# A change to a kernel

A Trainium2 kernel in raw Bass. Each change is traced through the code before it is run; then its result is given, and at the end why.

## The inputs

From the reference program:

~~~python
kernel_name = 'mk_decoder_preln_d1_seqx_r2_4d5424'
~~~

The reference program's inputs, by name, type and shape:

~~~text
x: float32 [4, 1024, 512]
ctx_1024: float32 [4, 64, 512]
L0_attn_W_qkv: float32 [512, 3072]
L0_attn_W_out: float32 [1024, 512]
L0_xattn_Wq: float32 [512, 512]
L0_xattn_Wk: float32 [512, 512]
L0_xattn_Wv: float32 [512, 512]
L0_xattn_Wo: float32 [512, 512]
L0_xattn_bo: float32 [512]
L0_xattn_Wbeta: float32 [16, 512]
L0_xattn_bbeta: float32 [16]
L0_xattn_Walpha: float32 [16, 512]
L0_xattn_balpha: float32 [16]
L0_xattn_gq: float32 [32]
L0_xattn_bq: float32 [32]
L0_xattn_gk: float32 [32]
L0_xattn_bk: float32 [32]
L0_ffn_router_w: float32 [512, 8]
L0_ffn_router_b: float32 [8]
L0_ffn_we_gate: float32 [8, 512, 512]
L0_ffn_we_up: float32 [8, 512, 512]
L0_ffn_we_down: float32 [8, 512, 512]
~~~

## The kernel

This version passes the check below. Parts that the changes do not touch are left out, as marked.

~~~python
from contextlib import ExitStack
import concourse.bass as bass
from concourse import mybir
import numpy as np
F32 = mybir.dt.float32
F32R = mybir.dt.float32r
BF16 = mybir.dt.bfloat16
I32 = mybir.dt.int32
U32 = mybir.dt.uint32
ALU = mybir.AluOpType
ACT = mybir.ActivationFunctionType
AXX = mybir.AxisListType.X
P = 128
B, T, D = 4, 1024, 512
TOK = B * T
NT = TOK // P
ET = D // P
H, HD = 16, 64
SCALE = HD ** -0.5
assert SCALE == 0.125
GH = 4
G = H // GH
QT = T // P
GW = 3 * GH * HD
WCOLS = ET * GW
XH, XD = 16, 32
TC = 64
CT = B * TC // P
NE = 8
BLK = 256
REG = TOK + BLK
NBLK = (2 * TOK) // BLK + NE - 1
NTAB = NBLK + 3
EPS = 1e-5
EPS_NORM = 1e-12
HW = D + 4
# ... lines 37 to 39 left out
def program(nc, io):
    dram = {}
    def scratch(name, shape, dt):
        dram[name] = nc.dram_tensor("scr_" + name, shape, dt).ap()
        return dram[name]
    scratch("xnT", (B, D, T), F32)
    scratch("kc", (B * TC, D), F32)
    scratch("vc", (B * TC, D), F32)
    scratch("ba", (2 * XH, B * TC), F32)
    scratch("mem", (B, XH, XD, XD), F32)
    scratch("attT", (NT, P, 8 * P), F32)
    scratch("rinv", (B * QT, 2, 8 * P), F32)
    scratch("hs", (NE * REG + BLK, HW), F32)
    with ExitStack() as keep:
        early = {
            "xT": keep.enter_context(nc.sbuf_tensor("early_xT", [P, 2, ET, T], F32R)),
            "wq": keep.enter_context(nc.sbuf_tensor("early_wq", [P, 2, ET, 2 * P], F32R)),
            "wv": keep.enter_context(nc.sbuf_tensor("early_wv", [P, 2, ET, GH * HD], F32R)),
            "stage": keep.enter_context(nc.sbuf_tensor("early_stage", [P, 3, ET * D], F32)),
# ... lines 59 to 64 stand in the diff
                "v2": first.enter_context(nc.sbuf_tensor("scan_v", [P, TC, XD // 2], F32)),
                "ab": first.enter_context(nc.sbuf_tensor("scan_ab", [P, 2, TC], F32)),
# ... lines 67 to 82 stand in the diff
    def __enter__(self):
        return self
    def __exit__(self, *a):
        self.ctx.__exit__(*a)
        if a[0] is None:
            self.nc.clear_and_free_semaphores(self.sems)
            self.nc.all_engine_barrier()
    def sb(self, name, shape, dt=F32):
        return self.ctx.enter_context(self.nc.sbuf_tensor(self.name + name, shape, dt))
    def ps(self, name, shape, dt=F32):
        return self.ctx.enter_context(self.nc.psum_tensor(self.name + name, shape, dt))
    def sem(self, name):
        self.sems.append(self.nc.alloc_semaphore(self.name + name))
        return self.sems[-1]
def wait_alone(eng, sem, value, counter):
    eng.wait_ge(sem, value)
    eng.sem_inc(counter, 1)
class Chain:
    def __init__(self, eng, sem, base=0, counter=None):
        self.eng, self.sem, self.base, self.n, self.counter = eng, sem, base, 0, counter
# ... lines 103 to 106 left out
    def sync(self):
        if self.counter is None:
            self.eng.wait_ge(self.sem, self.base + self.n)
        else:
            wait_alone(self.eng, self.sem, self.base + self.n, self.counter)
# ... lines 112 to 114 left out
def context_phase(nc, io, dram, scan, early):
    with Room(nc, "c_") as rm:
        xT, wq, wv, ident = early["xT"], early["wq"], early["wv"], early["ident"]
        cos, sin = early["stage"][:, 1, 0:T], early["stage"][:, 1, T:2 * T]
        keys = scan["keys"][:, :].rearrange("p (c d) -> p c d", c=CT)
# ... lines 120 to 128 left out
        ctx = rm.sb("ctx", [P, CT, D])
# ... lines 130 to 144 left out
        s_x = [rm.sem(f"x{i}") for i in range(QT)]
        s_raw = [rm.sem(f"raw{i}") for i in range(2)]
        s_whi = rm.sem("whi")
        s_wlo = rm.sem("wlo")
        s_bn = rm.sem("bn")
        s_mv = rm.sem("mv")
        s_sd = rm.sem("sd")
        s_rstd = rm.sem("rstd")
        s_xn = rm.sem("xn")
        s_xt = rm.sem("xt")
# ... lines 155 to 157 left out
        s_ctx = rm.sem("ctx")
# ... lines 159 to 162 left out
        s_tab = rm.sem("tab")
# ... lines 164 to 177 left out
        block = rm.ctx.enter_context(nc.Block())
        @block.sync
        def _(sp):
            def load_x(t):
                sp.dma_start(xt[:, t, :], io["x"][t * P:(t + 1) * P, :]).then_inc(s_x[t], 16)
            def weights(dst, src, sem):
                sp.dma_start(dst[:, :, :], io[src].rearrange("(e p) n -> p e n", p=P)).then_inc(sem, 16)
            load_x(0)
            sp.dma_start(ident[:, :], io["ident"]).then_inc(s_id, 16)
            load_x(1)
            sp.dma_start(ctx[:, :, :], io["ctx"].rearrange("(t p) d -> p t d", p=P)).then_inc(s_ctx, 16)
            load_x(2)
            weights(wvc, "wvT", s_wvc)
            load_x(3)
            weights(wg, "wgT", s_wg)
            sp.dma_start(gb[:, :], io["gbias"].partition_broadcast(P)).then_inc(s_wg, 16)
            load_x(4)
            weights(wk, "wkT", s_wk)
            for t in range(5, QT):
                load_x(t)
            sp.dma_start(cos, io["cos"]).then_inc(s_cs, 16)
            sp.dma_start(sin, io["sin"]).then_inc(s_cs, 16)
            for c in range(CT):
                sp.wait_ge(s_v, c + 1)
                sp.dma_start(dram["vc"][c * P:(c + 1) * P, :], vn[:, c, :]).then_inc(s_out, 16)
            sp.wait_ge(s_gc, CT)
            sp.dma_start(dram["ba"][:, :], gT[:, :]).then_inc(s_out, 16)
            sp.wait_ge(s_out, 16 * (CT + 1))
        @block.gpsimd
        def _(gp):
            gp.memset(eps[:, :], EPS).then_inc(s_eps, 1)
            gp.memset(scl[0:64, :], SCALE).then_inc(s_eps, 1)
            gp.wait_ge(s_eps, 2)
            gp.memset(scl[64:P, :], 1.0).then_inc(s_eps, 1)
            gp.wait_ge(s_ctx, 16)
            gp.dma_start(raw[:, 0, :], io["wqk"][0]).then_inc(s_raw[0], 16)
            gp.dma_start(raw[:, 1, :], io["wv"][0]).then_inc(s_raw[1], 16)
            for i, w in enumerate((wq, wv)):
                gp.wait_ge(s_whi, i + 1)
                gp.tensor_tensor(w[:, 1, :, :].rearrange("p e n -> p (e n)"), raw[:, i, :],
                                 w[:, 0, :, :].rearrange("p e n -> p (e n)").bitcast(F32),
                                 ALU.subtract).then_inc(s_wlo, 1)
        @block.scalar
        def _(act):
# ... lines 222 to 272 left out
        def _(pe):
            def turn_x(t):
# ... lines 275 to 280 left out
                mm.then_inc(s_xt, 1)
# ... lines 282 to 329 left out
        @block.vector
        def _(dve):
            ch = Chain(dve, s_dve)
            def stats(t):
                dve.wait_ge(s_x[t], 16)
                dve.bn_stats(bst[:, :], xt[:, t, :]).then_inc(s_bn, 1)
                dve.wait_ge(s_bn, t + 1)
                dve.bn_aggr(mv[:, t % 2, :], bst[:, :]).then_inc(s_mv, 1)
                dve.wait_ge(s_mv, t + 1)
            def normalise(t):
                dve.wait_ge(s_sd, t + 1)
                dve.reciprocal(rstd[:, t % 2:t % 2 + 1], sd[:, t % 2:t % 2 + 1]).then_inc(s_rstd, 1)
                dve.wait_ge(s_rstd, t + 1)
                if t >= 2:
                    dve.wait_ge(s_xt, t - 1)
                dve.tensor_scalar(xn[:, t % 2, :], xt[:, t, :], mv[:, t % 2, 0:1],
                                  rstd[:, t % 2:t % 2 + 1], ALU.subtract, ALU.mult).then_inc(s_xn, 1)
            def low(t):
                dve.wait_ge(s_xhi, t + 1)
                cols = slice(t * P, (t + 1) * P)
                dve.tensor_tensor(xT[:, 1, :, cols], pX[t % 2][:, :].rearrange("p (e t) -> p e t", e=ET),
                                  xT[:, 0, :, cols].bitcast(F32), ALU.subtract).then_inc(s_xlo, 1)
            stats(0)
            for t in range(QT):
                if t + 1 < QT:
                    stats(t + 1)
                normalise(t)
                if t:
                    low(t - 1)
                if t == 4:
                    for c in range(CT):
                        dve.wait_ge(s_G, c + 1)
                        dve.tensor_tensor(gt[:, c, :], (pG, pV[1])[c][:, 0:2 * XH], gb[:, :], ALU.add).then_inc(s_g1, 1)
            for c in range(CT):
                dve.wait_ge(s_g2, c + 1)
# ... lines 365 to 372 stand in the diff
        cos, sin = stage[:, 1, 0:T], stage[:, 1, T:2 * T]
        tmp = stage[:, 2, :].rearrange("p (c r n) -> p c r n", c=2, r=2)
        part = rm.sb("part", [P, 2, 512])
        xt = rm.sb("xt", [P, 2, ET, P])
        bst = rm.sb("bst", [P, 6])
        mv = rm.sb("mv", [P, 2])
        nw = rm.sb("nw", [P, 5])
        rot = early["rot"]
# ... lines 381 to 391 left out
        ident = early["ident"]
        mask = rm.sb("mask", [P, T], BF16)
        M, sp1 = (scan["keys"][:, k * D:(k + 1) * D].rearrange("p (i j) -> p i j", j=XD) for k in range(2))
        coef = rm.sb("coef", [P, XD // 2])
        keys, sq = scan["keys"], xt[:, :, :, :].rearrange("p a e t -> p (a e t)")
# ... lines 397 to 399 left out
        S = [rm.ps(f"S{i}", [P, T // (1 + i)]) for i in range(2)]
        PT = [rm.ps(f"PT{i}", [P, 512]) for i in range(2)]
        O = rm.ps("O", [P, 512])
        Z = [rm.ps(f"Z{i}", [P, 512]) for i in range(2)]
        s_const = rm.sem("const")
        s_key = rm.sem("key")
        s_kvar = rm.sem("kvar")
        s_ksd = rm.sem("ksd")
        s_kn = rm.sem("kn")
        s_kst = rm.sem("kst")
        s_k2 = rm.sem("k2")
        s_pool = rm.sem("pool")
        s_sc = rm.sem("sc")
        s_mem = rm.sem("mem")
        s_load = [rm.sem(f"load{i}") for i in range(2)]
        s_xload = [rm.sem(f"xload{i}") for i in range(2)]
        s_high = rm.sem("high")
        s_wlow = rm.sem("wlow")
        s_xlow = rm.sem("xlow")
        s_zfull = rm.sem("zfull")
        s_zfree = rm.sem("zfree")
        s_rm = rm.sem("rm")
        s_radd = rm.sem("radd")
        s_rhi = rm.sem("rhi")
        s_rot = rm.sem("rot")
        s_vhi = rm.sem("vhi")
        s_stack = [rm.sem(f"stack{i}") for i in range(2)]
        s_sfull = rm.sem("sfull")
        s_nb = rm.sem("nb")
        s_exp = rm.sem("exp")
# ... lines 430 to 435 left out
        s_ofree = rm.sem("ofree")
        s_ost = [rm.sem(f"ost{i}") for i in range(4)]
        s_rst = rm.sem("rst")
        s_sumT = rm.sem("sumT")
        s_sums = rm.sem("sums")
        s_wm = [rm.sem(f"wm{k}") for k in range(6)]
        s_wmhi = rm.sem("wmhi")
        s_wmlo = rm.sem("wmlo")
# ... lines 444 to 446 left out
        s_flo = rm.sem("flo")
        s_scan = rm.sem("scan")
        s_x = [rm.sem(f"x{i}") for i in range(2)]
        s_bn = rm.sem("bn")
        s_mv = rm.sem("mv")
        s_rstd = rm.sem("rstd")
        s_xn = rm.sem("xn")
        s_xt = rm.sem("xt")
        s_xs = rm.sem("xs")
        s_xst = [rm.sem(f"xst{i}") for i in range(2)]
        NG = B * G
        U = NG * GH * QT
        GU = GH * QT
        NPAIR = U // 2
# ... lines 461 to 576 left out
                return xT[:, 0, e, cols], xT[:, 1, e, cols]
            w = wq if p[0] == "wq" else wv
            return (w[:, 0, :, :].rearrange("p e n -> p (e n)"), w[:, 1, :, :].rearrange("p e n -> p (e n)"))
        def x_rows(z):
            return (z[1] // (G * GH // 2)) if z[0] == "q" else z[1] // G
        def x_piece(p):
# ... lines 583 to 591 stand in the diff
                i, sl = hg // 2, hg % 2
                if hg >= 2:
                    sp.wait_ge(s_sfull, QT * (hg - 1))
                for r in range(4):
                    if r == 0:
                        sp.wait_ge(s_rhi, 4 * (i + 1))
                    if r == 2:
                        sp.wait_ge(s_rot, 4 * (i + 1))
# ... lines 600 to 606 left out
            def store(k):
# ... lines 608 to 610 left out
                sp.wait_ge(s_ofree, k + 1)
                sp.dma_start(dram["attT"][t:t + 2, o * HD:(o + 1) * HD, f * P:(f + 1) * P]
                             .rearrange("a d t -> d a t"),
                             ot[:, k % 4, :].rearrange("d (a t) -> d a t", a=2)).then_inc(s_ost[k % 4], 16)
            def store_sums(b):
                sp.wait_ge(s_sums, b + 1)
                sp.dma_start(dram["rinv"][b * QT:(b + 1) * QT, :, :].rearrange("q a (f p) -> (q a f) p", p=P),
                             rT[:, :]).then_inc(s_rst, 16)
            def fetch_tile(m):
                if m >= 2:
                    sp.wait_ge(s_xst[m % 2], 32 * (m // 2))
                if m >= QT and m % QT < 2:
                    sp.wait_ge(s_xlow, xcount[("x", m // QT, 0)])
                sp.dma_start(xt[:, m % 2, :, :].rearrange("p e t -> p (e t)"), io["x"][T + m * P:T + (m + 1) * P, :]).then_inc(s_x[m % 2], 16)
            def store_tile(m, a):
                b, t = m // QT + 1, m % QT
                sp.wait_ge(s_xs, 2 * m + a + 1)
                sp.dma_start(dram["xnT"][b:b + 1, a * 2 * P:(a + 1) * 2 * P, t * P:(t + 1) * P]
                             .rearrange("o (e p) t -> p (o e) t", p=P), xt[:, m % 2, 2 * a:2 * a + 2, :]).then_inc(s_xst[m % 2], 16)
            def load_piece(b):
                for i in range(2):
                    sp.wait_ge(s_xst[i], 16 * QT * b)
                sp.dma_start(source(("x", b, 0)), x_piece(("x", b, 0))).then_inc(s_xload[0], 16)
            for half in range(2):
                for b in range(B):
# ... lines 636 to 639 left out
                    sp.dma_start(scan["v2"][dst, :, :], v[:, half]).then_inc(s_scan, 16)
                    for a in range(2):
                        sp.dma_start(scan["ab"][dst, a, :], dram["ba"][a * XH:(a + 1) * XH, rows]
                                     ).then_inc(s_scan, 16)
            stack(0)
            stack(1)
            sp.wait_ge(s_kn, 1)
            sp.dma_start(dram["kc"].rearrange("(c p) d -> p c d", p=P),
                         keys[:, :].rearrange("p (c d) -> p c d", c=CT)).then_inc(s_kst, 16)
            fetch_tile(0)
            sp.wait_ge(s_kst, 16)
            for half in range(2):
                for b in range(B):
                    p0 = half * B * XH + b * XH
                    sp.dma_start(scan["k2"][p0:p0 + XH, :, :],
                                 dram["kc"][b * TC:(b + 1) * TC, :].rearrange("t (h j) -> h t j", h=XH)
                                 ).then_inc(s_k2, 16)
            def load_front(j):
                i = NG * GH // 2 - 1
                if j == 0:
                    for k in range(2):
                        sp.wait_ge(s_xst[k], 16 * QT * (B - 1))
                    for k in range(4):
                        sp.wait_ge(s_ost[k], 16 * NPAIR // B // 4)
                    sp.wait_ge(s_rst, 16)
                    sp.wait_ge(s_zfull, zi[("q", i, 3)] + 1)
                else:
                    sp.wait_ge(s_radd, 4 * (i + 1))
                sp.dma_start(front_rows(j), dram["attT"][j:j + 1, :, :].rearrange("o p (f t) -> p (o f) t", t=P)
                             ).then_inc(s_first[j], 16)
                for a in range(2):
                    sp.dma_start(front_sums(j)[a * 64:(a + 1) * 64, :],
                                 dram["rinv"][j, a:a + 1, :].rearrange("a n -> (a n)").partition_broadcast(64)
                                 ).then_inc(s_first[j], 16)
            for u in range(U + 6):
                if u == U + 3:
                    store_sums(B - 1)
# ... lines 677 to 686 left out
                for a in range(2):
                    if tile_in(u, 11 + 4 * a) is not None:
                        store_tile(tile_in(u, 11 + 4 * a), a)
                if u % (GU * G) == GU * (G - 1) and u // (GU * G) + 1 < B:
                    load_piece(u // (GU * G) + 1)
            sp.wait_ge(s_rst, 16 * B)
            for i in range(4):
# ... lines 694 to 701 stand in the diff
                    gp.wait_ge(s_xst[i], 16 * QT * p[1])
                return x_piece(p)
            def load_x(b):
                gp.wait_ge(s_rot, 4 * (b * G * GH // 2 - 1) + 2)
                gp.dma_start(source(("x", b, 3)), x_rows_of(("x", b, 3))).then_inc(s_xload[1], 16)
            def load(k):
                p = by_raw[k]
                if k >= 2:
                    q = by_raw[k - 2]
                    if q[0] == "x":
                        gp.wait_ge(s_xlow, xcount[q])
                    else:
                        gp.wait_ge(s_wlow, wcount[q])
                if p[0] == "x":
                    src = x_rows_of(p)
                elif p[0] == "wq":
                    src = io["wqk"][pair_of(p[1])]
                else:
                    src = io["wv"][p[1] % G]
                gp.dma_start(source(p), src).then_inc(s_load[k % 2], 16)
            def low(p):
                if p[0] != "x":
                    hi, lo = target(p)
                    gp.wait_ge(s_high, pidx[p] + 1)
                    gp.tensor_tensor(lo, source(p), hi.bitcast(F32), ALU.subtract).then_inc(s_wlow, 1)
# ... lines 727 to 734 left out
            gp.wait_ge(s_pool, 1)
            gp.affine_select(out=mask[:, T - P:T], in_=mask[:, T - P:T], compare_op=ALU.is_ge, fill=MASKED,
                             base=0, pattern=[[-1, P]], channel_multiplier=1).then_inc(s_pool, 1)
            def rope_add(i, c):
                gp.wait_ge(s_zfree, zi[("q", i, 2 * c + 1)] + 1)
                gp.tensor_tensor(tmp[:, c, 0, :], tmp[:, c, 0, :], part[:, 0, :], ALU.subtract).then_inc(s_radd, 1)
                gp.tensor_tensor(tmp[:, c, 1, :], tmp[:, c, 1, :], part[:, 1, :], ALU.add).then_inc(s_radd, 1)
            def rope_low(i, c):
                cols = slice(c * 512, (c + 1) * 512)
                for r in range(2):
                    gp.wait_ge(s_rhi, 4 * i + 2 * c + r + 1)
                    gp.tensor_tensor(rot[:, 2 + r, cols], tmp[:, c, r, :], rot[:, r, cols].bitcast(F32),
                                     ALU.subtract).then_inc(s_rot, 1)
            rs = Chain(gp, s_rstd)
            rs.step(gp.memset(nw[:, 4:5], -0.5))
            def norm_tile(m):
                gp.wait_ge(s_mv, m + 1)
# ... lines 752 to 757 left out
                gp.tensor_scalar(xt[:, m % 2, :, :], xt[:, m % 2, :, :], mv[:, 0:1], nw[:, 3:4], ALU.subtract,
                                 ALU.mult).then_inc(s_xn, 1)
# ... lines 760 to 766 left out
            def load_next():
                last = NG * GH // 2 - 1
                gp.wait_ge(s_zfree, zi[("q", last, 3)] + 1)
                gp.wait_ge(s_rot, 4 * (last + 1))
                gp.wait_ge(s_wlow, len(wcount))
                for sl in range(2):
                    gp.wait_ge(s_stack[sl], 192 * (last + 1))
                for k in range(6):
                    gp.dma_start(stage[:, k // 2, k % 2 * T:(k % 2 + 1) * T],
                                 io["wmem"][k // 3][:, k % 3 * T:(k % 3 + 1) * T]).then_inc(s_wm[k], 16)
            def context_start():
                gp.wait_ge(s_scan, 16 * 24)
                gp.wait_ge(s_k2, 16 * 8)
# ... lines 780 to 802 left out
            def tail_low(k):
                gp.wait_ge(s_wmhi, k + 1)
                gp.tensor_tensor(xT[:, 1, k, :], tail(k), xT[:, 0, k, :].bitcast(F32),
                                 ALU.subtract).then_inc(s_wmlo, 1)
            def at_turn(u):
                return u // GU % G == G - 1 and u // (GU * G) + 1 < B and u % GU < QT
            for u in range(U + 2):
# ... lines 810 to 820 left out
                if b < B and w == 6:
# ... lines 822 to 836 left out
                    context_row(ROWS_AT.index(u))
                if u == ROWS_AT[-1] + 2:
                    for a in range(2):
                        gp.dma_start(dram["mem"][:, :, a * half:(a + 1) * half, :].rearrange("b h i j -> (b h) (i j)"),
                                     M[a * 64:(a + 1) * 64, :, :].rearrange("p i j -> p (i j)")).then_inc(s_mem, 16)
            gp.wait_ge(s_mem, 32)
# ... lines 843 to 850 stand in the diff
                return pe.matmul(out, lhs(1), rhs(0), start=False, stop=stop)
            def z_ready(z):
                if zi[z] >= 2:
                    pe.wait_ge(s_zfree, zi[z] - 1)
                if z[0] in ("q", "v"):
                    w = ("wq" if z[0] == "q" else "wv", z[1])
                    if w in wcount:
                        pe.wait_ge(s_wlow, wcount[w])
            def x_ready(z, e):
                x = ("x", x_rows(z), z[2] // 2 * 2 + e // 2)
                if x in xcount and z[2] % 2 == 0 and e % 2 == 0:
                    pe.wait_ge(s_xlow, xcount[x])
# ... lines 863 to 884 left out
            def scores(u):
# ... lines 886 to 889 left out
                if u >= 2:
                    pe.wait_ge(s_exp, u - 1)
# ... lines 892 to 898 left out
                mm.then_inc(s_sfull, 1)
            def turn(u):
                qt = tile_of(u)
                k = pt_index(u)
                pe.wait_ge(s_exp, u + 1)
# ... lines 904 to 912 left out
            def values(k):
# ... lines 914 to 916 left out
                if k:
                    pe.wait_ge(s_ofree, k)
# ... lines 919 to 933 left out
            def turn_tile(u, m, a):
                if m + a:
                    pe.wait_ge(s_xs, 2 * m + a)
                pe.wait_ge(s_xn, m + 1)
                if values_done(u):
                    pe.wait_ge(s_ofree, values_done(u))
# ... lines 940 to 942 left out
                mm.then_inc(s_xt, 1)
            def values_at(u, k):
                for a in range(2):
                    for lag in range(1, 4):
                        if tile_in(u, 9 + 4 * a + lag) is not None:
                            pe.wait_ge(s_xs, 2 * tile_in(u, 9 + 4 * a + lag) + a + 1)
                for lag in range(1, 4):
                    if sums_turn(u - lag) is not None:
                        pe.wait_ge(s_sums, sums_turn(u - lag) + 1)
                values(k)
            def turn_sums(b, out):
                pe.wait_ge(s_exp, GU * G * (b + 1))
# ... lines 955 to 974 left out
            for u in range(U + 6):
# ... lines 976 to 979 left out
                if u == U + 2:
                    last = U // QT * PER - 1
                    pe.wait_ge(s_ptlo, last - (last - LATE) % 4 + 1)
                    turn_sums(B - 1, Z[0][:, 0:P])
                fill(u, 0)
                if sums_turn(u) is not None:
                    pe.wait_ge(s_ofree, values_done(u))
                    turn_sums(sums_turn(u), O[:, 2 * P:3 * P])
                for a in range(2):
                    if tile_in(u, 9 + 4 * a) is not None:
                        turn_tile(u, tile_in(u, 9 + 4 * a), a)
                if 2 <= u < U + 2:
                    turn(u - 2)
# ... lines 993 to 1000 stand in the diff
                if p in ridx:
                    act.wait_ge(s_load[ridx[p] % 2], 16 * (ridx[p] // 2 + 1))
                else:
                    act.wait_ge(s_xload[p[2] // 3], 16 * p[1])
                if p[0] == "x" and p[1]:
                    act.wait_ge(s_zfull, zi[("q", p[1] * G * GH // 2 - 1, p[2] // 2 * 2 + 1)] + 1)
# ... lines 1007 to 1010 left out
                act.activation(hi, source(p), ACT.Copy).then_inc(s_high, 1)
            def rope_high(i, c):
                act.wait_ge(s_radd, 4 * i + 2 * c + 2)
# ... lines 1014 to 1016 left out
                for r in range(2):
                    act.activation(rot[:, r, c * 512:(c + 1) * 512], tmp[:, c, r, :],
                                   ACT.Copy).then_inc(s_rhi, 1)
            def v_high(n, j):
# ... lines 1021 to 1023 left out
                act.activation(v2[:, n % 2, 2 * j:2 * j + 2, :, 0, :],
                               zbank(("v", n, j))[:, :].rearrange("p (t h d) -> p t h d", t=2, h=GH),
                               ACT.Copy).then_inc(s_vhi, 1)
            def exps(u):
                act.wait_ge(s_nb, u + 1)
# ... lines 1029 to 1033 left out
                act.activation(pb[u % 2][:, 0:cols], S[u % 2][:, slice(*score_columns(u))], ACT.Exp,
                               bias=nmax[:, u % GU:u % GU + 1], scale=-1.0,
                               accum_out=rsum[:, b % 2, col:col + 1]).then_inc(s_exp, 1)
# ... lines 1037 to 1049 left out
            def key_root(k):
                act.wait_ge(s_kvar, k + 1)
                act.activation(kst[1], kst[0], ACT.Sqrt).then_inc(s_ksd, 1)
            def tail_high(k):
                act.wait_ge(s_wm[k], 16)
# ... lines 1055 to 1069 left out
            for u in range(U + 6):
# ... lines 1071 to 1077 left out
                        high(p)
                for i, c in rope_turn(u):
                    rope_high(i, c)
                for n, j in ends(v_steps(u - 1), 8):
                    v_high(n, j)
                if u in TAIL_HIGH:
# ... lines 1084 to 1091 stand in the diff
            def per_head(x):
                return x.unsqueeze(2).broadcast_to([P, CH, XD])
            def per_dim(x):
                return x.unsqueeze(1).broadcast_to([P, CH, XD])
            def key_variance():
                ch.step(dve.tensor_reduce(kst[0], heads(keys[:, :]), AXX, ALU.add))
# ... lines 1098 to 1101 left out
                dve.tensor_scalar(kst[0], kst[0], 1.0 / XD, EPS, ALU.mult, ALU.add).then_inc(s_kvar, 1)
            def key_norm():
                dve.wait_ge(s_ksd, 1)
                ch.step(dve.reciprocal(kst[2], kst[1]))
                ch.step(dve.tensor_tensor(heads(keys[:, :]), heads(keys[:, :]), per_head(kst[2]), ALU.mult))
            def key_affine():
                dve.wait_ge(s_const, 32)
                ch.step(dve.tensor_tensor(heads(keys[:, :]), heads(keys[:, :]), per_dim(gk), ALU.mult))
                ch.step(dve.tensor_tensor(heads(keys[:, :]), heads(keys[:, :]), per_dim(bk), ALU.add))
            def key_length():
                ch.step(dve.tensor_tensor(sq, keys[:, :], keys[:, :], ALU.mult))
                dve.tensor_reduce(kst[0], heads(sq), AXX, ALU.add).then_inc(s_kvar, 1)
            def key_unit():
                dve.wait_ge(s_ksd, 2)
                ch.step(dve.tensor_scalar(kst[2], kst[1], EPS_NORM, None, ALU.max))
                ch.step(dve.reciprocal(kst[3], kst[2]))
                dve.tensor_tensor(heads(keys[:, :]), heads(keys[:, :]), per_head(kst[3]), ALU.mult
                                  ).then_inc(s_kn, 1)
            def x_low(p):
                k = pidx[p]
                hi, lo = target(p)
                dve.wait_ge(s_high, k + 1)
                dve.tensor_tensor(lo, source(p), hi.bitcast(F32), ALU.subtract).then_inc(s_xlow, 1)
            def rope_mult(i, j):
# ... lines 1126 to 1130 left out
                if i:
                    dve.wait_ge(s_rot, 4 * i - 2 + 2 * c)
                if a and i + c:
                    dve.wait_ge(s_radd, 4 * i + 2 * c)
                out = (tmp[:, c, 0, :], tmp[:, c, 1, :]) if a == 0 else (part[:, 0, :], part[:, 1, :])
                dve.tensor_tensor(out[0], zbank(z)[:, :], first[:, cols], ALU.mult).then_inc(s_rm, 1)
                dve.tensor_tensor(out[1], zbank(z)[:, :], second[:, cols], ALU.mult).then_inc(s_zfree, 1)
            def tile_stats(m):
                dve.wait_ge(s_x[m % 2], 16 * (m // 2 + 1))
                dve.bn_stats(bst[:, :], xt[:, m % 2, :, :].rearrange("p e t -> p (e t)")).then_inc(s_bn, 1)
                dve.wait_ge(s_bn, m + 1)
                if m:
                    dve.wait_ge(s_xn, m)
                dve.bn_aggr(mv[:, :], bst[:, :]).then_inc(s_mv, 1)
            def tile_out(m, a):
                dve.wait_ge(s_xt, 2 * m + a + 1)
                dve.tensor_copy(xt[:, m % 2, 2 * a:2 * a + 2, :].rearrange("p e t -> p (e t)"),
                                O[:, 2 * P:4 * P]).then_inc(s_xs, 1)
            def v_low(n, j):
                dve.wait_ge(s_vhi, 4 * n + j + 1)
# ... lines 1151 to 1154 left out
            def rowmax(u):
                cols = (tile_of(u) + 1) * P
                dve.wait_ge(s_sfull, u + 1)
                sc = S[u % 2][:, slice(*score_columns(u))]
                dve.tensor_tensor_reduce(out=sc, in0=sc, in1=mask[:, T - cols:T], scale=-1.0, scalar=-MASKED,
                                         op0=ALU.add, op1=ALU.min,
                                         accum_out=nmax[:, u % GU:u % GU + 1]).then_inc(s_nb, 1)
# ... lines 1162 to 1171 left out
            def sums(b):
                dve.wait_ge(s_sumT, b + 1)
                if b:
                    dve.wait_ge(s_rst, 16 * b)
                turned = O[:, 2 * P:3 * P] if b + 1 < B else Z[0][:, 0:P]
                dve.reciprocal(rT[:, :], turned).then_inc(s_sums, 1)
            def out_add(k):
# ... lines 1179 to 1183 left out
                if k >= 4:
                    dve.wait_ge(s_ost[k % 4], 16 * (k // 4))
                dve.tensor_tensor(ot[:, k % 4, :].rearrange("d (a t) -> d a t", a=2),
                                  O[0:HD, :].rearrange("d (a t) -> d a t", a=4)[:, 0:4:3, :],
                                  otmp[:, :].rearrange("d (a t) -> d a t", a=2), ALU.add).then_inc(s_ofree, 1)
            def front_low(j):
                dve.wait_ge(s_fhi, j + 1)
                dve.tensor_tensor(front[:, j, 1, :, :], front_rows(j), front[:, j, 0, :, :].bitcast(F32),
                                  ALU.subtract).then_inc(s_flo, 1)
# ... lines 1193 to 1203 left out
            for u in range(U + 6):
# ... lines 1205 to 1207 left out
                if u == 0:
                    dve.wait_ge(s_pool, 2)
# ... lines 1210 to 1218 left out
                if u == U + 2:
                    sums(B - 1)
# ... lines 1221 to 1228 left out
                for i, j in ends(q_steps(u - 1), 4):
                    if j == 3:
                        rope_mult(i, j)
                if sums_turn(u) is not None:
                    sums(sums_turn(u))
                for a in range(2):
                    if tile_in(u, 9 + 4 * a) is not None:
# ... lines 1236 to 1241 stand in the diff
    def sb(self, name, shape, dt=F32):
        return self.room.sb(self.name + name, shape, dt)
    def ps(self, name, shape, dt=F32):
# ... lines 1245 to 1280 stand in the diff
    return early["wq" if a == 0 else "wv"][:, :, :, :].rearrange("p k e n -> p (k e n)")
def pad(eng, dram, route, zero, e):
    z = eng.value_load(route["tab"][0:1, 3, e:e + 1], min_val=0, max_val=(NE - 1) * REG + TOK)
    return eng.dma_start(dram["hs"][bass.ds(z, BLK), :].rearrange("(a p) d -> p a d", p=P), zero[:, :, :])
def memory_phase(rm, nc, io, dram, route, early):
    mw = rm.sb("mw", [P, 2, ET, D], F32R)
# ... lines 1287 to 1290 left out
    ap = early["rot"][:, :, :].rearrange("p (j a) (f t) -> p j a f t", j=2, t=P)
# ... lines 1292 to 1301 left out
    hn = rm.sb("hn", [P, 4, HW])
# ... lines 1303 to 1309 left out
    ident = route["ident"]
    zero = route["zero"]
# ... lines 1312 to 1316 left out
    it = rm.sb("it", [P, NTAB], I32)
    itok = rm.sb("itok", [P, 4], I32)
# ... lines 1319 to 1372 left out
    whi, wlo, raw = route["whi"], route["wlo"], route["raw"]
# ... lines 1374 to 1385 left out
    def sweep(eng, step, steps=NT + LAG):
# ... lines 1387 to 1399 left out
    def wait_turn(eng, r, kind, j):
        at, _ = nth(turns, r, 3, kind, j)
# ... lines 1402 to 1419 left out
    def sync(sp):
# ... lines 1421 to 1434 left out
        def load_x(r, j):
            t = r * QT + j
            wait_alone(sp, s["x2"], t - 1 + CR, s["any"])
            sp.dma_start(x[:, j % 2, :], io["x"][bass.ds(t * P, P), :]).then_inc(s[f"xl{j % 2}"], 16)
        def step(r, i):
# ... lines 1440 to 1446 left out
            if here(r, i - 2):
                t = r * QT + i - 2
                wait_alone(sp, s["x3"], t + 1 + CR, s["any"])
                sp.dma_start(io["out"][bass.ds(t * P, P), :], x3[:, i % 2, :]).then_inc(s[f"st3{i % 2}"], 16)
# ... lines 1451 to 1463 left out
        for i in range(2):
            sp.wait_ge(s[f"st3{i}"], 16 * (B * QT // 2 + 1))
        sp.dma_start(dram["hs"][NE * REG:NE * REG + BLK, :].rearrange("(a p) d -> p a d", p=P),
                     zero[:, :, :]).then_inc(s["zero"], 16)
        sp.wait_ge(s["fin"], 1)
        pad(sp, dram, route, zero, 0).then_inc(s["zero"], 16)
        sp.wait_ge(s["zero"], 32)
    def pool(gp):
        pool = Chain(gp, s["pool"])
        pool.do(gp.memset(bd[:, :, :], 0.0))
        pool.do(gp.memset(zero[:, :, :], 0.0))
# ... lines 1475 to 1478 left out
        pool.do(gp.iota(it[:, :], pattern=[[1, NTAB]], base=0, channel_multiplier=0))
# ... lines 1480 to 1482 left out
        pool.do(gp.affine_select(out=lower[:, :, :], in_=lower[:, :, :], compare_op=ALU.is_ge, fill=0.0,
                                 base=0, pattern=[[1, NE], [-1, NE]], channel_multiplier=0))
        pool.do(gp.affine_select(out=tri[:, :], in_=tri[:, :], compare_op=ALU.is_ge, fill=0.0,
                                 base=-1, pattern=[[1, P]], channel_multiplier=-1))
        pool.step(gp.tensor_copy(itf[:, :], it[:, :]))
        pool.step(gp.tensor_copy(tok[:, :], itok[:, :]))
        pool.do(gp.tensor_scalar(zero[:, :, C_TOK:C_TOK + 1], tok[:, 0:BLK // P].unsqueeze(2),
                                 float(TOK + 4 * P), None, ALU.add))
        pool.do(gp.tensor_copy(iota8[:, :], itf[:, 0:NE]))
        pool.do(gp.tensor_scalar(thr[:, 1:], itf[:, 1:TOK // BLK], float(BLK), None, ALU.mult))
# ... lines 1493 to 1499 left out
        def step(r, i):
            t = r * QT + i
            if here(r, i - 4) and after(r, i - 4, 2):
                gp.wait_ge(s[f"sc{(i - 6) % 4}"], 32 * (r * QT // 4 + (i - 6) // 4 + 1))
                gp.sem_inc(s["scd"], 1)
            if here(r, i):
# ... lines 1506 to 1511 stand in the diff
            if here(r, i + 2) and after(r, i + 2, 3):
                att_scale(r, i + 2)
            if isinstance(r, int) and t == 2:
                gp.wait_ge(s["wl"], 2)
                for k in range(3):
                    gp.dma_start(route["raw"][:, k, :], io["we"][0, k]).then_inc(s["pre"], 16)
            if here(r, i - 4):
# ... lines 1519 to 1530 left out
                for k in range(2):
                    gp.indirect_dma_start(dram["hs"][:, :],
# ... lines 1533 to 1742 left out
    def vector(dve):
# ... lines 1744 to 1907 left out
        dve.tensor_copy(hn[:, :, D:HW], tok[:, :].unsqueeze(2).broadcast_to([P, 4, HW - D])).then_inc(s["side"], 1)
# ... lines 1909 to 1929 left out
        dve.tensor_copy(route["tab"][:, 3, 0:NE], fill[:, :]).then_inc(s["fin"], 1)
# ... lines 1931 to 1938 left out
        E, before, t0, t1 = (tb[:, k, :] for k in range(4))
        ch.step(dve.tensor_tensor(past[:, :, :], itf[:, :].unsqueeze(2).broadcast_to([P, NTAB, NE]),
                                  end[:, :].unsqueeze(1).broadcast_to([P, NTAB, NE]), ALU.is_ge))
        ch.step(dve.tensor_reduce(E, past[:, :, :], AXX, ALU.add))
        ch.step(dve.tensor_tensor(past[:, :, :], past[:, :, :],
                                  nb[:, :].unsqueeze(1).broadcast_to([P, NTAB, NE]), ALU.mult))
        ch.do(dve.tensor_scalar(t1, E, NE - 0.5, None, ALU.is_lt))
        ch.do(dve.tensor_scalar(route["expert"][:, :], E, NE - 1.0, None, ALU.min))
        ch.step(dve.tensor_reduce(before, past[:, :, :], AXX, ALU.add))
        ch.step(dve.tensor_tensor(before, itf[:, :], before, ALU.subtract))
        ch.step(dve.scalar_tensor_tensor(out=before, in0=before, scalar=float(BLK), in1=t1,
# ... lines 1950 to 1952 left out
        dve.tensor_copy(route["tab"][:, 1, :], t0).then_inc(route["tabbed"], 1)
    return sync, pool, tensor, scalar, vector
def expert_phase(rm, nc, io, dram, route):
    WM = ET * D
    RT = BLK // P
    raw = route["raw"]
    rows = route["hn"][:, 0:RT, :]
# ... lines 1960 to 1964 left out
    dest = rm.sb("dest", [P, RT], I32)
    hT, aT = (route["mw"][:, k, :, :].rearrange("p e n -> p (e n)").rearrange("p (a f r) -> p a f r", a=2, f=ET)
              for k in range(2))
    sil, a32 = route["x2b"][:, 0:2, :], route["x2b"][:, 2:4, :]
    y = route["x2"]
    ident = route["ident"]
    part = rm.sb("part", [P, 1], I32)
    partf = rm.sb("partf", [P, 1])
    same = rm.sb("same", [P, NTAB])
    first = rm.sb("first", [P, NTAB])
    source = rm.sb("source", [P, 3, NTAB], I32)
    ix = rm.sb("ix", [P, 3], I32)
    pT, pG, pU, pY = route["banks"]
    def w(k, a):
# ... lines 1979 to 1985 stand in the diff
    HALF = WM // 2
    SKIP = 1 << 16
    def sync(sp):
        def load_rows(j):
            r = sp.value_load(route["tab"][0:1, 1, bass.ds(j, 1)], min_val=0, max_val=NE * REG)
            sp.dma_start(rows[:, :, :], dram["hs"][bass.ds(r, BLK), :].rearrange("(t p) d -> p t d", p=P)
                         ).then_inc(s["rows"], 16)
        for k in range(4):
            sp.wait_ge(route["scattered"][k], 32 * NT // 4)
        sp.dma_start(rows[:, :, :], dram["hs"][0:BLK, :].rearrange("(t p) d -> p t d", p=P)
                     ).then_inc(s["rows"], 16)
        for e in range(1, NE):
            pad(sp, dram, route, route["zero"], e).then_inc(s["padded"], 16)
        sp.wait_ge(s["padded"], 16 * (NE - 1))
        sp.wait_ge(route["tabbed"], 1)
        with sp.Fori(0, NBLK - 1) as j:
            wait_alone(sp, s["Th"], 2 * j + 2, s["any"])
            wait_alone(sp, s["nxt"], j + 1, s["any"])
            load_rows(j + 1)
        for t in range(RT):
            sp.wait_ge(s[f"st{t}"], 16 * NBLK)
    def pool(gp):
        gp.iota(part[:, :], pattern=[[0, 1]], base=0, channel_multiplier=1).then_inc(s["part"], 1)
        gp.wait_ge(s["part"], 1)
        gp.tensor_copy(partf[:, :], part[:, :]).then_inc(s["part"], 1)
        gp.wait_ge(s["src"], 6)
        we = io["we"].rearrange("e k p n -> (e k p) n")
        def point(j):
            gp.tensor_copy(ix[:, :].unsqueeze(2), source[:, :, bass.ds(j, 1)]).then_inc(s["ix"], 1)
        def fetch(k):
            gp.indirect_dma_start(raw[:, k, :], None, we, bass.IndirectOffsetOnAxis(ap=ix[:, k:k + 1], axis=0),
                                  bounds_check=NE * 3 * P - 1, oob_is_err=False).then_inc(s[f"raw{k}"], 16)
        def add_rows(t):
            gp.indirect_dma_start(io["out"][:, :],
                                  bass.IndirectOffsetOnAxis(ap=dest[:, t:t + 1], axis=0),
                                  y[:, t, :], None, compute_op=ALU.add).then_inc(s[f"st{t}"], 16)
        point(1)
        gp.wait_ge(s["ix"], 1)
        for k in range(2):
            wait_alone(gp, s[f"wlo{k}"], 2, s["any"])
            fetch(k)
        with gp.Fori(0, NBLK - 1) as j:
            wait_alone(gp, s["wlo2"], 2 * j + 2, s["any"])
            fetch(2)
            for k in range(3):
                wait_alone(gp, s[f"raw{k}"], 16 * j + 16, s["any"])
            point(j + 2)
            wait_alone(gp, s["ix"], j + 2, s["any"])
            wait_alone(gp, s["wlo0"], 2 * j + 4, s["any"])
            fetch(0)
            wait_alone(gp, s["y"], 2 * j + 1 + CR, s["any"])
            add_rows(0)
            wait_alone(gp, s["y"], 2 * j + 2 + CR, s["any"])
            add_rows(1)
            wait_alone(gp, s["wlo1"], 2 * j + 4, s["any"])
            fetch(1)
            for t in range(RT):
                gp.wait_ge(s[f"st{t}"], 16 * j + 16)
            gp.sem_inc(s["added"], 1)
        for k in range(2):
            gp.wait_ge(s[f"raw{k}"], 16 * NBLK)
        for t in range(RT):
            gp.wait_ge(s["y"], 2 * (NBLK - 1) + t + 1 + CR)
            add_rows(t)
    def tensor(pe):
# ... lines 2051 to 2060 left out
        def product(j, k, out, h, sem):
            if h == 0:
                pe.wait_ge(s[f"wlo{k}"], 2 * j + 2)
# ... lines 2064 to 2179 left out
        ch.step(dve.tensor_tensor(same[:, 1:NTAB], route["expert"][:, 1:NTAB], route["expert"][:, 0:NTAB - 1],
                                  ALU.is_equal))
        ch.step(dve.tensor_scalar(first[:, :], route["expert"][:, :], float(3 * P), None, ALU.mult))
# ... lines 2183 to 2232 left out
def kernel(**inputs):
# ... lines 2234 to 2239 left out
    def two(w, i):
# ... lines 2241 to 2263 left out
    io = {n[3:]: nc.dram_tensor(n, x.shape, mybir.dt.from_np(x.dtype), kind="ExternalInput").ap()
          for n, x in arrays.items()}
    io["out"] = nc.dram_tensor("out", (TOK + BLK, D), F32, kind="ExternalOutput").ap()
# ... lines 2267 to 2269 left out
~~~

## The check

Each version is built for the chip and then run in the instruction-level simulator with its race detector on. The run must end, and the outputs must be finite and agree with the reference within bounds. A version can fail by a data race, a semaphore race, a deadlock, NaN or inf, wrong values, a read of memory that it has not written, or a refusal by the build. The simulator fills memory that was never written with NaN and refuses most reads of bytes that still belong to an earlier tile. The race detector takes semaphore waits and drains, with what follows from them, as order. Queue order serves between TensorE's matmuls and transposes, except in the row-tile case below; on another engine it does not order a compute instruction's write after an earlier compute instruction's read, whatever the distance. It also counts as data races, when nothing orders them, two engines on one PSUM bank and 32-partition quadrant, reads included; two matmuls from different row tiles of one tiling mode into one bank and quadrant; and two Pool instructions in which different Q7 cores both read or both write the same 16 partitions, the cores being counted from each operand's start partition. A wait on an engine's compute instruction covers its earlier compute instructions. Most reads of SBUF or PSUM bytes last written under another tensor's name are refused, padding included.

## Change 1, to the kernel above

~~~diff
--- before.py
+++ after.py
@@ -59,6 +59,7 @@
             "ident": keep.enter_context(nc.sbuf_tensor("early_ident", [P, P], F32)),
             "rot": keep.enter_context(nc.sbuf_tensor("early_rot", [P, 4, T], F32R)),
         }
+        rm = keep.enter_context(Room(nc, ""))
         with ExitStack() as first:
             scan = {
                 "k2": first.enter_context(nc.sbuf_tensor("scan_k", [P, TC, XD], F32)),
@@ -67,16 +68,16 @@
                 "keys": first.enter_context(nc.sbuf_tensor("scan_keys", [P, CT * D], F32)),
             }
             context_phase(nc, io, dram, scan, early)
-            attention_phase(nc, io, dram, scan, early)
+            attention = attention_phase(rm, io, dram, scan, early)
         route = {
-            "expert": keep.enter_context(nc.sbuf_tensor("expert", [P, NTAB], F32)),
-            "tab": keep.enter_context(nc.sbuf_tensor("tab", [P, 4, NTAB], I32)),
+            "expert": rm.ctx.enter_context(nc.sbuf_tensor("expert", [P, NTAB], F32)),
+            "tab": rm.ctx.enter_context(nc.sbuf_tensor("tab", [P, 4, NTAB], I32)),
             "raw": early["stage"],
             "ident": early["ident"],
-            "zero": keep.enter_context(nc.sbuf_tensor("zero", [P, BLK // P, HW], F32)),
+            "zero": rm.ctx.enter_context(nc.sbuf_tensor("zero", [P, BLK // P, HW], F32)),
             "early": early,
         }
-        last_phases(nc, io, dram, route, early)
+        last_phases(rm, nc, io, dram, route, early, attention)
 class Room:
     def __init__(self, nc, name):
         self.nc, self.name, self.ctx, self.sems = nc, name, ExitStack(), []
@@ -365,8 +366,21 @@
                 ch.step(dve.tensor_scalar(gt2[:, c, :], gt2[:, c, :], 1.0, None, ALU.add))
                 dve.reciprocal(gt[:, c, :], gt2[:, c, :]).then_inc(s_g3, 1)
             low(QT - 1)
-def attention_phase(nc, io, dram, scan, early):
-    with Room(nc, "a_") as rm:
+class Stage:
+    def __init__(self, room, name):
+        self.room, self.name, self.ctx = room, name, ExitStack()
+    def __enter__(self):
+        return self
+    def __exit__(self, *a):
+        self.ctx.__exit__(*a)
+    def sb(self, name, shape, dt=F32):
+        return self.ctx.enter_context(self.room.nc.sbuf_tensor(self.name + name, shape, dt))
+    def ps(self, name, shape, dt=F32):
+        return self.ctx.enter_context(self.room.nc.psum_tensor(self.name + name, shape, dt))
+    def sem(self, name):
+        return self.room.sem(self.name + name)
+def attention_phase(room, io, dram, scan, early):
+    with Stage(room, "a_") as rm:
         wq, wv, xT = early["wq"], early["wv"], early["xT"]
         stage = early["stage"]
         raw = stage[:, 0, :].rearrange("p (a n) -> p a n", a=2)
@@ -583,9 +597,17 @@
             c, e = p[2] // 2, p[2] % 2
             return (dram["xnT"][p[1]:p[1] + 1, e * 2 * P:(e + 1) * 2 * P, c * 512:(c + 1) * 512]
                     .rearrange("o (e p) t -> p (o e) t", p=P))
-        block = rm.ctx.enter_context(nc.Block())
-        @block.sync
-        def _(sp):
+        def handed_over(eng, stores):
+            eng.wait_ge(s_ofree, NPAIR)
+            eng.wait_ge(s_flo, 2)
+            eng.wait_ge(s_wmlo, 4)
+            eng.wait_ge(s_sums, B)
+            if stores:
+                eng.wait_ge(s_rst, 16 * B)
+                for i in range(4):
+                    eng.wait_ge(s_ost[i], 16 * NPAIR // 4)
+                eng.wait_ge(s_mem, 32)
+        def sync(sp):
             sp.dma_start(gk, io["gk"].partition_broadcast(P)).then_inc(s_const, 16)
             sp.dma_start(bk, io["bk"].partition_broadcast(P)).then_inc(s_const, 16)
             def stack(hg):
@@ -694,8 +716,8 @@
                 sp.wait_ge(s_ost[i], 16 * NPAIR // 4)
             for i in range(2):
                 sp.wait_ge(s_xst[i], 16 * QT * (B - 1))
-        @block.gpsimd
-        def _(gp):
+            handed_over(sp, True)
+        def pool(gp):
             gp.memset(mask[:, :], 0.0).then_inc(s_pool, 1)
             def x_rows_of(p):
                 for i in range(2):
@@ -843,8 +865,8 @@
             for k in range(6):
                 gp.wait_ge(s_wm[k], 16)
             gp.wait_ge(s_wmlo, 4)
-        @block.tensor
-        def _(pe):
+            handed_over(gp, True)
+        def tensor(pe):
             def split_mm(out, lhs, rhs, start, stop):
                 pe.matmul(out, lhs(0), rhs(0), start=start, stop=False)
                 pe.matmul(out, lhs(0), rhs(1), start=False, stop=False)
@@ -993,8 +1015,8 @@
                 fill(u, 1)
                 if values_turn(u) is not None and values_turn(u) % 2 == 0:
                     values_at(u, values_turn(u))
-        @block.scalar
-        def _(act):
+            handed_over(pe, False)
+        def scalar(act):
             def high(p):
                 k = pidx[p]
                 hi, lo = target(p)
@@ -1084,8 +1106,8 @@
                     tail_high(TAIL_HIGH.index(u))
                 if u in (U + 1, U + 2):
                     front_high(u - U - 1)
-        @block.vector
-        def _(dve):
+            handed_over(act, True)
+        def vector(dve):
             ch = Chain(dve, s_key)
             def heads(x):
                 return x.rearrange("p (h j) -> p h j", j=XD)
@@ -1236,6 +1258,10 @@
                         tile_out(tile_in(u, 9 + 4 * a), a)
                 if u in (U + 2, U + 3):
                     front_low(u - U - 2)
+            handed_over(dve, True)
+        spare = [s_const, s_key, s_kvar, s_ksd, s_kn, s_kst, s_k2, s_scan, s_pool, s_bn, s_mv, s_rstd, s_xn, s_xt, s_xs,
+                 *s_xst, *s_x, *s_load, *s_xload, s_xlow, s_wlow, s_high, s_rm, s_radd, s_rhi, s_rot]
+        return sync, pool, tensor, scalar, vector, spare
 class Part:
     def __init__(self, room, name):
         self.room, self.name = room, name
@@ -1245,36 +1271,41 @@
         return self.room.ps(self.name + name, shape, dt)
     def sem(self, name):
         return self.room.sem(self.name + name)
-def last_phases(nc, io, dram, route, early):
-    with Room(nc, "") as rm:
-        for k in ("whi", "wlo"):
-            route[k] = [rm.sem(f"e_{k}{i}") for i in range(3)]
-        for k in ("pre", "tabbed", "zeroed"):
-            route[k] = rm.sem(f"r_{k}")
-        route["scattered"] = [rm.sem(f"r_sc{i}") for i in range(4)]
-        one = memory_phase(Part(rm, "m_"), nc, io, dram, route, early)
-        two = expert_phase(Part(rm, "e_"), nc, io, dram, route)
-        block = rm.ctx.enter_context(nc.Block())
-        @block.sync
-        def _(sp):
-            one[0](sp)
-            two[0](sp)
-        @block.gpsimd
-        def _(gp):
-            one[1](gp)
-            two[1](gp)
-        @block.tensor
-        def _(pe):
-            one[2](pe)
-            two[2](pe)
-        @block.scalar
-        def _(act):
-            one[3](act)
-            two[3](act)
-        @block.vector
-        def _(dve):
-            one[4](dve)
-            two[4](dve)
+def last_phases(rm, nc, io, dram, route, early, attention):
+    for k in ("whi", "wlo"):
+        route[k] = [rm.sem(f"e_{k}{i}") for i in range(3)]
+    for k in ("pre", "tabbed", "zeroed"):
+        route[k] = rm.sem(f"r_{k}")
+    route["scattered"] = [rm.sem(f"r_sc{i}") for i in range(4)]
+    route["spare"] = attention[5]
+    one = memory_phase(Part(rm, "m_"), nc, io, dram, route, early)
+    two = expert_phase(Part(rm, "e_"), nc, io, dram, route)
+    block = rm.ctx.enter_context(nc.Block())
+    @block.sync
+    def _(sp):
+        attention[0](sp)
+        one[0](sp)
+        two[0](sp)
+    @block.gpsimd
+    def _(gp):
+        attention[1](gp)
+        one[1](gp)
+        two[1](gp)
+    @block.tensor
+    def _(pe):
+        attention[2](pe)
+        one[2](pe)
+        two[2](pe)
+    @block.scalar
+    def _(act):
+        attention[3](act)
+        one[3](act)
+        two[3](act)
+    @block.vector
+    def _(dve):
+        attention[4](dve)
+        one[4](dve)
+        two[4](dve)
 def expert_weights(early, k, a):
     if k < 2:
         return early["xT"][:, k, 2 * a:2 * a + 2, :].rearrange("p e t -> p (e t)")
@@ -1506,6 +1537,9 @@
                 if isinstance(r, int) and t == 0:
                     gp.wait_ge(s["c"], 16 * 6)
                 gp.wait_ge(s["x2"], t + 1 + CR)
+                if t == QT:
+                    for sem in route["spare"]:
+                        gp.sem_clear(sem)
                 if after(r, i, 4):
                     gp.wait_ge(s["x3"], t - 3 + CR)
                 gp.tensor_tensor(x2b[:, i % 4, :], x2[:, i % 2, :], bo[:, :], ALU.add).then_inc(s["x2b"], 1)
@@ -1979,7 +2013,8 @@
         return expert_weights(route["early"], k, a)
     names = ("any padded rows raw0 raw1 raw2 Th thi tlo ahi alo G U sil mul "
              "Y y st0 st1 added nxt side arg gate wt part src ix").split()
-    s = {k: rm.sem(k) for k in names}
+    s = dict(zip(names, route["spare"]))
+    assert len(s) == len(names)
     for k in range(3):
         s[f"whi{k}"], s[f"wlo{k}"] = route["whi"][k], route["wlo"][k]
     CR = 2
~~~

### Trace

1. Hunks in order.
- `program`: a `Room(nc, "")` opens before the scan tensors. `expert`, `tab` and `zero` move to `rm.ctx`.
- `Stage`: it holds its own tensors but takes semaphores from the room.
- `attention_phase`: its block and closing barrier go. It returns five functions and `spare`.
- `handed_over` ends all five functions, with `stores` False only on TensorE.
- `last_phases`: one block runs attention, memory and expert code per engine.
- Memory pool step: `sem_clear` over `spare` at `t == QT`.
- Expert: its semaphores come from `spare`.

2. Removed barrier. Leaving `Room("a_")` used to clear the semaphores and run `all_engine_barrier`. Now `Stage.__exit__` frees SBUF and PSUM at trace time, so memory tensors may take the same bytes. All order must come from `handed_over`.

3. Can a memory-phase instruction overtake VectorE? Every engine waits for `s_ofree` at `NPAIR`, `s_flo` at 2 and `s_sums` at `B`. With NG = 16, GH = 4 and QT = 8, U is 512 and NPAIR is 256. `out_add` raises `s_ofree` once per k, and `store(k)` waits for k + 1, so 256 is its last value. `front_low` runs at U+2 and U+3, giving 2. `sums` runs once per batch, giving 4. A wait on a compute instruction covers the engine's earlier compute instructions, so VectorE's work is covered.

4. ScalarE. Its late printed work is `front_high` at U+1 and U+2. `front_low` waits for `s_fhi` at j + 1, so `s_flo` = 2 lies behind `front_high(1)`. The tail splits are met through `s_wmhi`, then `s_wmlo` = 4.

5. TensorE. The last values matmuls feed the last `out_add`, and `turn_sums(B - 1)` feeds `sums(B - 1)`. The old S, PT, O and Z banks are therefore quiet when `s_ofree` and `s_sums` are full. The Trainium skill makes two engines in one PSUM bank and quadrant an error. The next phase's writer is TensorE after its own `handed_over`, and that closes this.

6. Pool. Its late work includes the tail subtractions, the context rows and the two DMAs of M. `s_mem` = 32 covers both DMAs and what they read. TensorE skips `s_mem`, but TensorE cannot write SBUF. It meets new SBUF operands only through producers that did wait.

7. DMAs in flight.
- `attT` stores: `s_ost[i]` at 16 * 64 = 1024 each, over four slots, equals 256 stores of 16.
- `rinv` stores: `s_rst` at 64.
- `xnT` stores: only SP waits for `s_xst` at its end. However, `load_front(0)` waits for `s_xst[k]` at 16 * 8 * 3 = 384 before it issues. ScalarE uses its result before `front_low`, so `s_flo` = 2 follows those stores too. Per slot there are 12 tiles times 2 stores times 16 = 384, which agrees.
- Scan and stack loads: `load_next` waits for `s_stack`. The scan loads are met by `context_start`, with `s_scan` at 384 and `s_k2` at 128, before M is stored.
DMAs share engines and complete in no fixed order, but each is met by a full completion count.

8. Could `handed_over` itself deadlock? Its targets are raised inside the attention functions, before any engine's `handed_over`. SP's stores are all issued before its wait. No cycle appears.

9. Count of the reused semaphores. `names` holds 15 in the first string (any to mul) and 13 in the second (Y to ix), 28 in all. `spare` holds 15 single ones up to `s_xs`, then 2 + 2 + 2 + 2 = 8, then 7, giving 30. `zip` takes 28, so `len(s) == len(names)` holds. `s_rhi` and `s_rot` are cleared and left unused.

10. Is each clear after the old waits? Pool first waits for `s["x2"]` at `t + 1 + CR`, with t = 8. VectorE's x2 for that tile comes after VectorE's `handed_over`. It needs x rows that SP loads after its attention code. It also needs products from TensorE, hence operands that ScalarE or VectorE prepared. The printed lines do not show the ScalarE link in full. Increments on the cleared semaphores are all in attention, and were waited for or precede a waited instruction.

11. Is each clear before the new uses? After the clears Pool issues the addition that raises `x2b`, and later memory tiles depend on it. Expert SP code first waits for `route["scattered"]` at `32 * NT // 4` = 256, from Pool scatters of later tiles. Pool's own expert code is later in its stream. VectorE reaches its expert code only after the last tiles. TensorE and ScalarE need those tiles too. `whi`, `wlo`, `pre` and `tabbed`, which may rise early, are not in `spare`. The memory phase's `any` and `side` are its own.

12. Does `t == QT` fire exactly once? `t = r * QT + i`, so `r * QT + i` must be 8, with r a Python integer. Neighbouring lines carry `isinstance(r, int) and t == 0`, which hints at rounds held in a register, and this line lacks that guard. `sweep`'s body is left out. Pool's step uses plain `gp.wait_ge(s["x2"], t + 1 + CR)`. The `Fori` loops of SP and Pool mostly write `wait_alone`, which would fit an unrolled Pool stream. If round 1 were dynamic, this Python test would not serve. The printed lines do not decide it.

13. Semaphore total. Attention's semaphores now stay allocated beside the memory set. Roughly seventy are attention's, and reuse saves 28. The core has 256, of which some are reserved, and the hidden memory names prevent a full sum.

14. Names. `nc` leaves the signature of `attention_phase`. Its printed uses, the block and the `Room`, are gone, and `Stage` takes `room.nc`. Prefixes `a_`, `m_` and `e_` stay distinct. The front data and tail weights handed to the memory phase sit in `early_rot` and other early tensors, written under their own names. The context Room closes with its barrier before anything of the new block starts.

15. Weighing. The handover waits cover all five engines and the DMAs, the counts match, and the clears fall between old and new use. The riskiest access is the first memory-phase write over attention buffers, closed by `handed_over(sp, True)` and its siblings. The remaining doubt is the `t == QT` test under the unseen sweep, with smaller doubts over the semaphore total. The forecast is a pass.

Verdict before the run: it passes the check (chance of passing: 69 in 100).

### Result

The version failed with a data race.

~~~text
RaceCondition: Single-core race (core 0)
READ(early_stage) without proper synchronization with prior op WRITE(early_stage) that updates a_wm4 to 16, but this READ only waited on a_wm4 >= 0. The prior op is SDMA packets on SWDGE queue 0 (qPoolDynamic) engines 0,1,2,3,4,5,6,7,8,9,10,11,12,13,14,15 (#63 on engine 0).
Prior Instruction I-4985 :  PL DMACopy out=[dt.float32@early_stage_set+4096:[[6144, 128], [1, 1024]]] in=[dt.float32@in_wmem_set+394240:[[3072, 128], [1, 1024]]] queue=qPoolDynamic mode=Copy oob_is_err=True cce_op=AluOpType.bypass single_packet=False ant_dge_precooked=False  update:S[a_wm4]+=16
Current Instruction I-32296 : DVE TensorReduce out=[dt.float32@m_wmean_set:[[64, 128], [1, 32]]] in=[dt.float32@early_stage_set+4096:[[6144, 128], [32, 32], [1, 32]]] op=AluOpType.add axis=AxisListType.X  update:S[m_wc]++1
~~~

## Trying a fix

The message says that VectorE's `TensorReduce` into `m_wmean` read `early_stage` while the Pool DMA that raises `a_wm4` to 16 was unordered with it; the read had waited for `a_wm4` >= 0 only. `load_next` issues six loads, k = 0 to 5, each with its own `s_wm[k]`. The new `eng.wait_ge(s_wmlo, 4)` follows four tail splits, so it likely vouches for loads 0 to 3 only. Pool alone waits for all six in its printed closing loop; the removed all-engine barrier used to pass that on. Steps 4 and 7 miss loads 4 and 5. A repair must give the readers both completions. In `handed_over`, one loop over the six semaphores serves VectorE and covers `a_wm5` and the other engines, whose reads are partly left out.

~~~diff
--- before.py
+++ after.py
@@ -603,4 +603,6 @@
             eng.wait_ge(s_wmlo, 4)
             eng.wait_ge(s_sums, B)
+            for k in range(6):
+                eng.wait_ge(s_wm[k], 16)
             if stores:
                 eng.wait_ge(s_rst, 16 * B)
~~~

Each `s_wm[k]` belongs to one DMA, so 16 means that this load has landed, and VectorE's later reads of `early_stage` follow all six. Pool issues the loads before its own `handed_over`, so no cycle arises, and none of these semaphores is in `spare`. No space or semaphore is added. A hidden second fault remains possible, above all in the `t == QT` clear if the round is held in a register, or in another unlisted handover. Chance of passing: 69 in 100.

The patched version deadlocked.

~~~text
DeadlockException: Deadlock detected!
simulate(): machine quiescent with 9 timeline(s) still parked — deadlock:
  The program has branches, so an instruction said to be still to come may never run.
  Core 0: PL is stuck at I-5558 (DMACopy, kernel.py:1568): it waits for descriptor-ring space: Sem113 is 0 and must be >= 48.
  Core 0: PE is stuck at I-20676 (Matmult, kernel.py:1623): m_mwl (Sem189) is 14 and must be >= 15. DVE I-33950 (TensorTensor, kernel.py:1902) would add 1, but comes 13 instructions after I-33928, where DVE is stuck; 3 more instructions would add to it.
  Core 0: DVE is stuck at I-33928 (EventSemaphore, just before kernel.py:1812): m_scd (Sem230) is 23 and must be >= 24. PL I-5563 (EventSemaphore, just before kernel.py:1547) would add 1, but comes 3 instructions after I-5558, where PL is stuck; 10 more instructions would add to it.
[cut]
~~~

### A second try, on top of the first

The first fault is gone, and another that it hid now shows. In the message, whose end is cut, Pool's `DMACopy` I-5558 waits for descriptor-ring space: Sem113 is 0 and must reach 48. DVE and PE wait behind Pool. Such a wait is for an earlier Pool DMA's completion count, which `gp.sem_clear(sem)` over `spare` has wiped. Printed Pool DMAs raise `s_load`, and `load_x` raises `s_xload[1]`; three batches of 16 make 48, so Sem113 is likely `s_xload[1]`. This repair leaves all three uncleared. `s_xload[0]` is raised by SP and may stay. That makes 30 - 3 = 27 for 28 names, so one more is needed: `s_nb`, raised in `rowmax`, awaited in `exps` and finished with the attention code.

~~~diff
--- before.py
+++ after.py
@@ -1263,5 +1263,5 @@
             handed_over(dve, True)
         spare = [s_const, s_key, s_kvar, s_ksd, s_kn, s_kst, s_k2, s_scan, s_pool, s_bn, s_mv, s_rstd, s_xn, s_xt, s_xs,
-                 *s_xst, *s_x, *s_load, *s_xload, s_xlow, s_wlow, s_high, s_rm, s_radd, s_rhi, s_rot]
+                 *s_xst, *s_x, s_xload[0], s_xlow, s_wlow, s_high, s_rm, s_radd, s_rhi, s_rot, s_nb]
         return sync, pool, tensor, scalar, vector, spare
 class Part:
~~~

Pool's ring waits now find the counts of `s_load` and `s_xload[1]` as the attention DMAs left them. The list holds 15 + 2 + 2 + 1 + 8 = 28, so the assertion holds and no semaphore is added. ScalarE's waits on `s_nb` precede the last `front_high`, which VectorE's `front_low` follows, so the clear comes after them. A left-out Pool DMA on a spare semaphore, or a fault in the expert code not yet reached, remains possible. Chance of passing: 77 in 100.

The patched version passed the check.

The pass confirms both repairs together: all six loads are met in `handed_over`, and the counts of `s_load` and `s_xload[1]` survive the clear. The patch cures both faults. It gives up reuse of those three semaphores and makes TensorE wait for the loads too. Which of the three was Sem113 stays likely only, no run tested the `s_nb` entry alone, the place of the last `exps` call before the last `front_high` rests on left-out lines, and the patched version was not run on a chip.

## Why change 1 failed

The first fault rests on the rule of the Trainium skill's DMA page that only the full completion count shows that data has landed. Before the change, `all_engine_barrier` in `Room.__exit__` passed Pool's closing waits to every engine. A chip has the same unordered read and could sum the bytes that the buffer held before, though the load may well land long before; not run.

The second fault has another rule, which the deadlock message and the pass together support: a later Pool DMA can wait, for descriptor-ring space, on the count that an earlier one raised. A semaphore raised by a Pool DMA therefore need not be free once the kernel's own waits on it are over. Before the change no printed line has a `gp.sem_clear` amid Pool's DMAs; `clear_and_free_semaphores` retired attention's semaphores when its room closed.

The trace in hindsight. Step 7 went wrong. It says of the DMAs that "each is met by a full completion count" but never lists the six loads that `load_next` itself issues; it cites that function only for its `s_stack` wait. Step 4 is right that `s_wmlo` = 4 meets the tail splits, but it did not set four splits against six loads. Step 6 passed over Pool's six closing waits. Step 14 accepted the tail weights without asking which wait shows them landed. Step 15's "cover all five engines and the DMAs" falls with step 7.

Steps 10 and 11 set the clear between the kernel's own old and new waits, and did not ask whether Pool's later DMAs still needed the old counts. Step 15's "the clears fall between old and new use" is false for that reason. `spare` held `*s_load` and `*s_xload`, and the printed `load` and `load_x` raise `s_load` and `s_xload[1]` from Pool DMAs.

The `t == QT` doubt of step 12 is not what either message reports. The recounted 256, 1024, 384 and 28 of 30 stand; the patched version has 28 of 28.

To carry over. When an all-engine barrier is replaced by listed waits, take every DMA issued before it, including loads meant for the next phase, and check that each engine which touches its bytes waits for that DMA's full count, itself or through an engine that did. A wait that one queue makes at its end protects the others only through an order that leads from it to them; here that was the barrier being removed. Before a semaphore is cleared for reuse in mid-stream, check whether Pool DMAs raise it: later ones may still wait on its count for ring space.
